# A change to a kernel

A Trainium2 kernel in raw Bass. Each change is traced through the code before it is run; then its result is given, and at the end why.

## The inputs

The reference program's inputs, by name, type and shape:

~~~text
x: float32 [6250, 256]
src: int32 [106250]
dst: int32 [106250]
edge_attr_256: float32 [106250, 256]
L0_gnn_Wq: float32 [256, 256]
L0_gnn_bq: float32 [256]
L0_gnn_Wk: float32 [256, 256]
L0_gnn_bk: float32 [256]
L0_gnn_Wv: float32 [256, 256]
L0_gnn_bv: float32 [256]
L0_gnn_We: float32 [256, 256]
L0_gnn_Ws: float32 [256, 256]
L0_gnn_bs: float32 [256]
L0_ffn_Wg: float32 [256, 8]
L0_ffn_bg: float32 [8]
L0_ffn_bias: float32 [8]
L0_ffn_W1: float32 [8, 256, 512]
L0_ffn_b1: float32 [8, 512]
L0_ffn_W2: float32 [8, 512, 256]
L0_ffn_b2: float32 [8, 256]
~~~

## The kernel

This version passes the check below. Parts that the changes do not touch are left out, as marked.

~~~python
from contextlib import ExitStack
import concourse.bass as bass
from concourse import mybir
F32 = mybir.dt.float32
I32 = mybir.dt.int32
ALU = mybir.AluOpType
ACT = mybir.ActivationFunctionType
AX_X = mybir.AxisListType.X
P = 128
H = 8
CH = 16
BIG = 1.0e30
PAD_DST = 1 << 20
LN_EPS = 1e-5
N_KV = 4
N_A = 4
N_W = 4
# ... lines 18 to 20 left out
def gnn_ffn(nc, x, src, dst, edge_attr, Wq, bq, Wk, bk, Wv, bv, We, Ws, bs, Wg, bg, gbias, W1, b1, W2, b2, out):
    N, D = x.shape
    E = edge_attr.shape[0]
    C = D // H
    KD = D // P
    NT = ceil_div(N, P)
    ET = ceil_div(E, P)
    NTAIL = N - (NT - 1) * P
    ETAIL = E - (ET - 1) * P
    NR = NT * P
    NCH = ceil_div(NT + ET - 1, CH)
    NCH += 1 - NCH % 2
    IT = NCH * CH
# ... lines 34 to 36 left out
    CP = C + 1
    UW = H * CP
# ... lines 39 to 42 left out
    with ExitStack() as ctx:
        def sb(name, shape, dt=F32, c=ctx):
            return c.enter_context(nc.sbuf_tensor(name, shape, dt))
        def sem(name, c=ctx):
            return c.enter_context(nc.semaphore(name))
        def counters(c, **credits):
            sems = {n: sem(n, c) for n in credits}
            def at(name, i):
                return i + (credits[name] + 1)
            def grant(eng, *names):
                for n in names:
                    eng.sem_inc(sems[n], credits[n])
            return sems, at, grant
        def dram(name, shape, dt=F32):
            return nc.dram_tensor(name, shape, dt, kind="Internal").ap()
# ... lines 58 to 61 left out
        kv_table = dram("kv_table", (NR, 2 * D))
# ... lines 63 to 67 left out
        iota_free = sb("iota_free", [P, P])
        iota_part = sb("iota_part", [P, 1])
        src_idx = sb("src_idx", [P, IT], I32)
        dst_loc = sb("dst_loc", [P, IT])
        mask = sb("mask", [P, IT])
        item_node_tile = sb("item_node_tile", [1, IT], I32)
        item_row = sb("item_row", [1, IT], I32)
        chunk_tile = sb("chunk_tile", [P, NCH])
        with ExitStack() as c1:
            def sb1(name, shape, dt=F32):
                return sb(name, shape, dt, c1)
            def ps1(name, shape):
                return c1.enter_context(nc.psum_tensor(name, shape, F32))
# ... lines 81 to 127 left out
            gathered = [sem(f"gathered_{n}", c1) for n in ("run", "src", "sel")]
# ... lines 129 to 140 left out
            def _(sp):
                with nc.allow_non_contiguous_dma(reason="the short tail row of the edge lists"):
# ... lines 143 to 157 left out
                    for b in range(IB):
                        n = rows_in(b)
                        sp.dma_start(run_table[b * P:b * P + n, :, :],
                                     run_f[0:n, b:b + 1, :].to_broadcast([n, H, P])).then_inc(run_written, 16)
                    sp.wait_ge(run_written, 16 * IB)
            @block.gpsimd
            def _(pool):
# ... lines 165 to 167 left out
                nc.gpsimd.tensor_copy(pad_run[:, :], last_dst[:, :].to_broadcast([1, P])).then_inc(pads_set, 1)
# ... lines 169 to 175 left out
                for rows, got, got_sem in ((run_rows, run_g, gathered[0]), (src_rows, src_g, gathered[1]),
                                           (sel_rows, sel_g, gathered[2])):
                    for b in range(IB):
                        n = rows_in(b)
                        nc.gpsimd.indirect_dma_start(
                            out=got[0:n, b, :], out_offset=None, in_=rows,
                            in_offset=bass.IndirectOffsetOnAxis(ap=t_idx[0:n, b:b + 1], axis=0)).then_inc(got_sem, 16)
            @block.vector
            def _(dve):
# ... lines 185 to 220 left out
                else:
                    dve.sem_inc(t_idx_ready, 1)
                if IB > nf:
                    v.tensor_scalar(t_idx[0:n, nf:IB], t_item[0:n, nf:IB], float(ET - 1), None, ALU.min).then_inc(t_idx_ready, 1)
                else:
                    dve.sem_inc(t_idx_ready, 1)
# ... lines 227 to 279 left out
        acc = sb("acc", [P, NT + 1, UW], F32, c_acc)
        def flat(ap):
            return ap.rearrange("p j d -> p (j d)")
        with ExitStack() as c2:
            def sb2(name, shape, dt=F32):
                return sb(name, shape, dt, c2)
            def ps2(name, shape):
                return c2.enter_context(nc.psum_tensor(name, shape, F32))
# ... lines 288 to 305 left out
            s, at, grant = counters(c2, loaded=0, ln_step=0, var_ready=0, sd_ready=0, xn_ready=0, xn_turned=2, xnT_ready=2,
# ... lines 307 to 317 left out
            def _(sp):
                for i, w in enumerate((Wq, Wk, Wv, Ws)):
                    sp.dma_start(w4[:, :, i * D:(i + 1) * D], w.rearrange("(k p) n -> p k n", p=P)).then_inc(s["loaded"], 16)
                for i, b in enumerate((bq, bk, bv, bs)):
                    sp.dma_start(b4[:, i * D:(i + 1) * D],
                                 b.rearrange("(o n) -> o n", o=1).to_broadcast([P, D])).then_inc(s["loaded"], 16)
# ... lines 324 to 326 left out
                def store(j, par):
                    sp.wait_ge(s["kv_out_ready"], at("kv_out_ready", j))
                    sp.dma_start(kv_table[bass.ds(j * P, P), :], kv_out[par][:, :]).then_inc(stored[par], 16)
                    sp.wait_ge(s["skip_out_ready"], at("skip_out_ready", j))
                    sp.dma_start(skip_table[bass.ds(j * P, P), :], skip_out[par][:, :]).then_inc(stored[par], 16)
# ... lines 332 to 335 left out
            def _(act):
                grant(act, "xnT_ready")
                act_pace = s["dve_pace"]
                def tile(j, par):
                    act.wait_ge(s["var_ready"], at("var_ready", j))
                    act.sem_inc(act_pace, 1)
# ... lines 342 to 347 left out
            def _(pe):
                grant(pe, "xn_turned", "projected")
# ... lines 350 to 368 left out
            def _(dve):
                v = nc.vector
                grant(dve, "q_out", "kv_out_ready", "skip_half")
# ... lines 372 to 374 left out
                def layernorm(j, par):
                    n = [0]
                    def then(ins):
# ... lines 378 to 380 left out
                        dve.sem_inc(s["dve_pace"], 1)
                    xj = flat(x_sb[:, :, :])[:, bass.ds(j * D, D)]
# ... lines 383 to 391 left out
                    assert n[0] == LN_STEPS
                    dve.wait_ge(s["xn_turned"], at("xn_turned", j - 2))
                    v.tensor_scalar(xn[par][:, :], xj, mv[:, 0:1], rstd[:, 0:1], ALU.subtract, ALU.mult).then_inc(s["xn_ready"], 1)
                def evacuate(j, par, first=False):
# ... lines 396 to 400 left out
                    v.tensor_tensor(flat(q_sb[:, :, :])[:, bass.ds(j * D, D)], ps_p[par][:, 0:D], b4[:, 0:D], ALU.add).then_inc(s["q_out"], 1)
                    dve.wait_ge(s["skip_half"], at("skip_half", j))
                    v.tensor_tensor(skip_out[par][:, :], skip_out[par][:, :], flat(x_sb[:, :, :])[:, bass.ds(j * D, D)],
# ... lines 404 to 409 left out
                pairs = (NT - 3) // 2
                with dve.Fori(0, pairs) as g:
# ... lines 412 to 415 left out
                for j in range(2 * pairs + 2, NT):
# ... lines 417 to 419 left out
        with ExitStack() as c3:
            def sb3(name, shape, dt=F32):
                return sb(name, shape, dt, c3)
            def ps3(name, shape):
                return c3.enter_context(nc.psum_tensor(name, shape, F32))
            KW = 2 * P + H
            we_sb = sb3("we_sb", [P, KD, D])
            a_ring = sb3("a_ring", [P, N_A, D])
            kv_ring = sb3("kv_ring", [P, N_KV, 2 * D])
            aT = [sb3(f"aT{i}", [P, D + P]) for i in range(2)]
            kq = [sb3(f"kq{i}", [P, D]) for i in range(2)]
            kqq = [sb3(f"kqq{i}", [P, D]) for i in range(2)]
            ve = sb3("ve", [P, 2, CH, UW])
            sel = sb3("sel", [P, 2, CH, P])
# ... lines 434 to 440 stand in the diff
            head_m = sb3("head_m", [P, 1], I32)
            pp8_i = sb3("pp8_i", [P, 1], I32)
            head = sb3("head", [P, 1])
            part8 = sb3("part8", [P, 1])
            am = sb3("am", [P, P])
            resets = sb3("resets", [P, P + 1])
            off_first = sb3("off_first", [P, P])
            off_last = sb3("off_last", [P, P])
            key_f = sb3("key_f", [P, 1])
            key_l = sb3("key_l", [P, 1])
            key_prev = sb3("key_prev", [P, 1])
# ... lines 452 to 454 left out
            diag_f = sb3("diag_f", [P, H])
# ... lines 456 to 464 left out
            node_key = sb3("node_key", [P, 1])
            pick = sb3("pick", [P, 1])
            unpick = sb3("unpick", [P, 1])
            carry = sb3("carry", [P, H])
            carry_d = sb3("carry_d", [P, H])
            carry_e = sb3("carry_e", [P, H])
            factor = sb3("factor", [P, H])
            ps_t = [ps3(f"ps_t3{i}", [P, 512]) for i in range(2)]
            ps_e = [ps3(f"ps_e{i}", [P, 512]) for i in range(2)]
            ps_u = [ps3(f"ps_u{i}", [P, 512]) for i in range(2)]
            ps_ak = ps3("ps_ak", [P, 512])
# ... lines 476 to 526 stand in the diff
                            sp.wait_ge(s["softmax_done"], at("softmax_done", c - 2))
                            sp.dma_start(run_c[par][:, :],
                                         run_table[bass.ds(c * CH, CH), :, :].rearrange("i h e -> (i h) e")).then_inc(run_loaded[par], 16)
                        row = sp.value_load(item_row[0:1, bass.ds(c * CH + i, 1)], min_val=0, max_val=E - P)
                        sp.wait_ge(s["a_turned"], at("a_turned", c * CH + (i - N_A)))
                        sp.dma_start(a_ring[:, i % N_A, :], edge_attr[bass.ds(row, P), :]).then_inc(a_loaded[i % N_A], 16)
                over_chunks(sp, load)
# ... lines 534 to 570 stand in the diff
                        elif kind == "softmax" and i == 4:
                            act.wait_ge(s["weighted"], at("weighted", (c - 2) * CH - 1))
                            act.sem_inc(s["act_pace"], 1)
# ... lines 574 to 583 stand in the diff
                grant(pe, "a_turned", "e_ready", "summed", "shifted_turned")
                pe.wait_ge(s["const_loaded"], 16)
                def turn(c, par, i):
                    pe.wait_ge(a_loaded[i % N_A], c * (16 * CH // N_A) + 16 * (i // N_A + 1))
                    pe.wait_ge(s["sel_ready"], at("sel_ready", c * CH + i))
                    pe.wait_ge(s["aT_ready"], at("aT_ready", c * CH + (i - 2)))
                    for k in range(KD):
                        t.transpose(ps_t[i % 2][:, k * P:(k + 1) * P], a_ring[:, i % N_A, k * P:(k + 1) * P], ident[:, :])
                    t.transpose(ps_t[i % 2][:, D:D + P], sel[:, par, i, :], ident[:, :]).then_inc(s["a_turned"], 1)
                def project(c, i):
                    n = pe.value_load(item_node_tile[0:1, bass.ds(c * CH + i, 1)], min_val=0, max_val=NT)
                    pe.wait_ge(s["aT_ready"], at("aT_ready", c * CH + i))
                    pe.wait_ge(s["ve_added"], at("ve_added", c * CH + (i - 2)))
                    pe.wait_ge(s["kq_ready"], at("kq_ready", c * CH + (i - 2)))
                    for k in range(KD):
                        t.matmul(ps_e[i % 2][:, 0:D], aT[i % 2][:, k * P:(k + 1) * P], we_sb[:, k, :], start=(k == 0), stop=(k == KD - 1))
# ... lines 600 to 611 stand in the diff
                            t.matmul(ps_k, ones[:, :], diag_k[:, :], start=True, stop=True)
                            pe.wait_ge(s["am_ready"], at("am_ready", c - 1))
                            t.transpose(ps_a, am[:, :], ident[:, :]).then_inc(s["am_turned"], 1)
                        elif kind == "softmax" and i == 1:
                            pe.wait_ge(s["r_ready"], at("r_ready", c - 1))
                            t.matmul(ps_r, ones[:, :], diag_r[:, :], start=True, stop=True).then_inc(s["max_spread"], 1)
                        elif kind == "softmax" and i == 3:
                            pe.wait_ge(s["f_ready"], at("f_ready", c - 1))
# ... lines 620 to 636 stand in the diff
                v.memset(max_prev[:, :], -BIG).then_inc(s["setup"], 1)
                v.memset(key_prev[:, :], -1.0).then_inc(s["setup"], 1)
                dve.wait_ge(s["iotas"], 2)
                v.tensor_scalar(head_m[:, :], head_i[:, :], H - 1, None, ALU.bitwise_and).then_inc(s["setup"], 1)
                v.tensor_copy(part8[:, :], pp8_i[:, :]).then_inc(s["setup"], 1)
# ... lines 642 to 649 stand in the diff
                                    ALU.add).then_inc(s["alpha_ready"], 1)
                def score(c, par, i):
                    e = ps_e[i % 2][:, 0:D]
                    kv = kv_ring[:, i % N_KV, :]
                    dve.wait_ge(s["e_ready"], at("e_ready", c * CH + i))
                    dve.wait_ge(kv_loaded[i % N_KV], c * (16 * CH // N_KV) + 16 * (i // N_KV + 1))
                    v.tensor_tensor(kq[i % 2][:, :], kv[:, 0:D], e, ALU.add).then_inc(s["ke_added"], 1)
                    v.tensor_tensor(by_head(ve[:, par, i, :], CP)[:, :, 0:C], by_head(kv[:, D:2 * D], C), by_head(e, C),
                                    ALU.add).then_inc(s["ve_added"], 1)
                    if i:
                        reduce(c, par, i - 1)
                    dve.wait_ge(s["ke_added"], at("ke_added", c * CH + i))
# ... lines 662 to 668 stand in the diff
                        n[0] += 1
                        ins.then_inc(s["sm_step"], 1)
                    def settle():
                        dve.wait_ge(s["sm_step"], (c - 1) * sum(SM) + (sum(SM[:part]) + n[0]))
                    run = run_c[1 - par]
                    if part == 0:
                        dve.wait_ge(s["alpha_ready"], at("alpha_ready", c * CH - 1))
                        v.scalar_tensor_tensor(out=by_head(am[:, :], H), in0=by_head(alpha[1 - par][:, :], H), scalar=SCALE,
                                               in1=mask[:, bass.ds((c - 1) * CH, CH)][:, :, None].to_broadcast([P, CH, H]),
                                               op0=ALU.mult, op1=ALU.add).then_inc(s["am_ready"], 1)
                        dve.wait_ge(run_loaded[1 - par], (c - (2 - par)) * 8 + 16)
                        step(v.tensor_scalar(key_f[:, :], run[:, 0:1], float(H), head[:, 0:1], ALU.mult, ALU.add))
                        step(v.tensor_scalar(key_l[:, :], run[:, P - 1:P], float(H), head[:, 0:1], ALU.mult, ALU.add))
                        step(v.tensor_tensor(resets[:, 1:P], run[:, 1:P], run[:, 0:P - 1], ALU.not_equal))
                        step(v.tensor_scalar(off_first[:, :], run[:, :], run[:, 0:1], -BIG, ALU.not_equal, ALU.mult))
                        step(v.tensor_scalar(off_last[:, :], run[:, :], run[:, P - 1:P], -BIG, ALU.not_equal, ALU.mult))
                        settle()
                        step(v.tensor_scalar(resets[:, 1:P], resets[:, 1:P], -BIG, None, ALU.mult))
                        step(v.tensor_scalar(diag_k[:, 0:P], ident[:, :], key_f[:, 0:1], None, ALU.mult))
                        step(v.tensor_scalar(diag_k[:, P:2 * P], ident[:, :], key_l[:, 0:1], None, ALU.mult))
                        v.tensor_scalar(diag_k[:, 2 * P:], ident[:, P - H:P], key_prev[:, 0:1], None, ALU.mult).then_inc(s["keyed"], 1)
                    elif part == 1:
                        dve.wait_ge(s["am_turned"], at("am_turned", c - 1))
                        settle()
                        step(v.tensor_tensor_scan(out=scan_f[:, :], data0=resets[:, 0:P], data1=ps_a, initial=-BIG, op0=ALU.add, op1=ALU.max))
                        settle()
                        step(v.tensor_tensor_scan(out=scan_b[:, ::-1], data0=resets[:, P:0:-1], data1=scan_f[:, ::-1], initial=-BIG,
                                                  op0=ALU.add, op1=ALU.max))
                        step(v.tensor_scalar(diag_r[:, P:2 * P], ident[:, :], scan_f[:, P - 1:P], None, ALU.mult))
                        step(v.tensor_scalar(diag_r[:, 2 * P:], ident[:, P - H:P], max_prev[:, 0:1], None, ALU.mult))
                        settle()
                        v.tensor_scalar(diag_r[:, 0:P], ident[:, :], scan_b[:, 0:1], None, ALU.mult).then_inc(s["r_ready"], 1)
                        step(v.tensor_scalar(not_f[:, :], ps_k, key_f[:, 0:1], -BIG, ALU.not_equal, ALU.mult))
                        step(v.tensor_scalar(not_l[:, :], ps_k, key_l[:, 0:1], -BIG, ALU.not_equal, ALU.mult))
                    elif part == 2:
                        step(v.tensor_copy(keys2[:, 0:1], ps_k[:, 0:1]))
                        step(v.tensor_copy(keys2[:, 1:2], ps_k[:, 2 * P:2 * P + 1]))
                        dve.wait_ge(s["max_spread"], at("max_spread", c - 1))
                        settle()
                        step(v.tensor_copy(carry[:, :], ps_r[:, 2 * P:]))
                        step(v.tensor_tensor(not_f[:, :], not_f[:, :], ps_r, ALU.add))
                        step(v.tensor_tensor(not_l[:, :], not_l[:, :], ps_r, ALU.add))
                        settle()
                        step(v.tensor_reduce(max_f[:, :], not_f[:, :], AX_X, ALU.max))
                        step(v.tensor_reduce(max_l[:, :], not_l[:, :], AX_X, ALU.max))
                        settle()
                        v.tensor_scalar(diag_f[:, :], ident[:, 0:H], max_f[:, 0:1], None, ALU.mult).then_inc(s["f_ready"], 1)
                    elif part == 3:
                        step(v.scalar_tensor_tensor(out=scan_b[:, :], in0=off_first[:, :], scalar=max_f[:, 0:1], in1=scan_b[:, :],
                                                    op0=ALU.add, op1=ALU.max))
                        step(v.tensor_tensor(same[:, :], keys2[:, 0:1], keys2[:, 1:2], ALU.is_equal))
                        step(v.tensor_scalar(node_key[:, :], chunk_tile[:, bass.ds(c - 1, 1)], float(P * H), part8[:, 0:1],
                                             ALU.mult, ALU.add))
                        settle()
                        step(v.scalar_tensor_tensor(out=off_last[:, :], in0=off_last[:, :], scalar=max_l[:, 0:1], in1=scan_b[:, :],
                                                    op0=ALU.add, op1=ALU.max))
                        step(v.tensor_scalar(pick[:, :], node_key[:, :], keys2[:, 0:1], same[:, 0:1], ALU.is_equal, ALU.mult))
                        step(v.tensor_copy(max_prev[:, :], max_l[:, :]))
                        step(v.tensor_copy(key_prev[:, :], key_l[:, :]))
                        settle()
                        dve.wait_ge(s["shifted_turned"], at("shifted_turned", c - 2))
                        v.tensor_tensor(shifted[:, :], ps_a, off_last[:, :], ALU.subtract).then_inc(s["shifted_ready"], 1)
                        step(v.tensor_scalar(unpick[:, :], pick[:, :], -1.0, 1.0, ALU.mult, ALU.add))
# ... lines 732 to 772 stand in the diff
            def sb4(name, shape, dt=F32):
                return sb(name, shape, dt, c4)
            wg_sb = sb4("wg_sb", [P, KD, NE])
            bg_sb = sb4("bg_sb", [P, NE])
            gb_sb = sb4("gb_sb", [P, NE])
            bias_sb = sb4("bias_sb", [P, NE])
            zeros = sb4("zeros", [P, 5 * D])
            skip = [sb4(f"skip{i}", [P, D]) for i in range(2)]
            den = sb4("den", [P, H])
            inv = sb4("inv", [P, H])
            att = sb4("att", [P, D])
# ... lines 784 to 796 left out
            s, at, grant = counters(c4, loaded=0, zero_set=0, zeroed=0, skip_free=2, ln_step=0, var_ready=0, sd_ready=0,
                                    xn_ready=0, xn_turned=2, xn_kept=2, xnT_ready=2, gated=2, logits_ready=2, act_pace=0, dve_pace=0,
# ... lines 799 to 801 left out
            def over_tiles4(eng, emit):
                with eng.Fori(0, NT // 2) as g:
                    emit(g * 2, 0)
                    emit(g * 2 + 1, 1)
                if NT % 2:
                    emit(NT - 1, 0)
# ... lines 808 to 810 left out
            def _(sp):
                sp.dma_start(wg_sb[:, :, :], Wg.rearrange("(k p) n -> p k n", p=P)).then_inc(s["loaded"], 16)
                sp.dma_start(bg_sb[:, :], bg.rearrange("(o n) -> o n", o=1).to_broadcast([P, NE])).then_inc(s["loaded"], 16)
                sp.dma_start(gb_sb[:, :], gbias.rearrange("(o n) -> o n", o=1).to_broadcast([P, NE])).then_inc(s["loaded"], 16)
                def load(j, par):
                    sp.wait_ge(s["skip_free"], at("skip_free", j - 2))
                    sp.dma_start(skip[par][:, :], skip_table[bass.ds(j * P, P), :]).then_inc(skip_loaded[par], 16)
# ... lines 818 to 825 left out
            def _(act):
                grant(act, "xnT_ready", "xn_kept")
                def tile(j, par):
                    act.wait_ge(s["var_ready"], at("var_ready", j))
                    act.sem_inc(s["act_pace"], 1)
                    nc.scalar.activation(sd[:, :], vp[:, :], ACT.Sqrt).then_inc(s["sd_ready"], 1)
                    act.wait_ge(s["xn_ready"], at("xn_ready", j))
                    nc.scalar.copy(flat(xn2[:, :, :])[:, bass.ds(j * UW, D)], xnc[par][:, :]).then_inc(s["xn_kept"], 1)
# ... lines 834 to 838 left out
            def _(pe):
                grant(pe, "gated", "xn_turned")
# ... lines 841 to 856 left out
            def _(dve):
                v = nc.vector
                grant(dve, "skip_free", "logits_ready")
# ... lines 860 to 863 left out
                def node_tile(j, par):
                    n = [0]
                    def then(ins):
# ... lines 867 to 869 left out
                        dve.sem_inc(s["dve_pace"], 1)
                    u = flat(acc[:, :, :])[:, bass.ds(j * UW, UW)].rearrange("p (h c) -> p h c", c=CP)
                    xj = flat(x1[:, :, :])[:, bass.ds(j * D, D)]
# ... lines 873 to 879 left out
                    dve.sem_inc(s["dve_pace"], 1)
# ... lines 881 to 904 left out
        with ExitStack() as c5:
# ... lines 906 to 954 left out
            def _(dve):
# ... lines 956 to 966 left out
                dve.sem_inc(diff_ready, 1)
# ... lines 968 to 1009 left out
        with ExitStack() as c6:
# ... lines 1011 to 1013 left out
            def _(pool):
                for j in range(NT):
                    for k in range(TOP):
                        nc.gpsimd.indirect_dma_start(
                            out=sorted_x, out_offset=bass.IndirectOffsetOnAxis(ap=slot_i[:, k, j:j + 1], axis=0),
                            in_=xn2[:, j, 0:D], in_offset=None).then_inc(scattered, 16)
                pool.wait_ge(scattered, 16 * NT * TOP)
        c_acc.close()
        with ExitStack() as c7:
# ... lines 1023 to 1037 left out
            s, at, grant = counters(c7, loaded=0, x_turned=2, tT_ready=2, h_summed=2, hid_ready=2, h_turned=2, hT_ready=2,
# ... lines 1039 to 1049 left out
            def _(sp):
                def load(b, par):
                    sp.wait_ge(s["x_turned"], at("x_turned", b - 2))
                    sp.dma_start(t_in[par][:, :], sorted_x[bass.ds(b * P, P), :]).then_inc(x_loaded[par], 16)
# ... lines 1054 to 1060 left out
                sp.dma_start(b1_sb[:, :], b1.rearrange("(o e) f -> o (e f)", o=1).to_broadcast([P, NE * F])).then_inc(s["loaded"], 16)
                sp.dma_start(b2_sb[:, :], b2.rearrange("(o e) f -> o (e f)", o=1).to_broadcast([P, NE * D])).then_inc(s["loaded"], 16)
# ... lines 1063 to 1066 left out
            def _(act):
                grant(act, "tT_ready", "hT_ready")
                def emit(b, par):
                    act.wait_ge(s["x_turned"], at("x_turned", b))
                    act.wait_ge(s["h_summed"], at("h_summed", b - 2))
                    nc.scalar.copy(tT[par][:, :], ps_t[par][:, 0:D]).then_inc(s["tT_ready"], 1)
                    act.wait_ge(s["h_turned"], at("h_turned", b))
                    act.sem_inc(s["act_pace"], 1)
                    act.wait_ge(s["y_summed"], at("y_summed", b - 2))
                    act.sem_inc(s["act_pace"], 1)
                    nc.scalar.activation(hT[par][:, :], ps_ht[par][:, :], ACT.Relu).then_inc(s["hT_ready"], 1)
                    act.wait_ge(s["y_ready"], at("y_ready", b))
                    act.dma_start(sorted_y[bass.ds(b * P, P), :], y[par][:, :]).then_inc(y_stored[par], 16)
# ... lines 1080 to 1083 left out
            def _(pe):
                t = nc.tensor
                grant(pe, "x_turned", "h_summed", "h_turned", "y_summed")
                def emit(b, par):
                    pe.wait_ge(x_loaded[par], (b - par) * 8 + 16)
                    pe.wait_ge(s["tT_ready"], at("tT_ready", b - 2))
                    for k in range(KD):
                        last = t.transpose(ps_t[par][:, k * P:(k + 1) * P], t_in[par][:, k * P:(k + 1) * P], ident[:, :])
                    last.then_inc(s["x_turned"], 1)
                    if isinstance(b, int):
                        pe.wait_ge(s["loaded"], 16 * (KD + KF + 2))
                    ex = pe.value_load(block_expert[0:1, bass.ds(b, 1)], min_val=0, max_val=NE - 1)
                    pe.wait_ge(s["tT_ready"], at("tT_ready", b))
                    pe.wait_ge(s["hid_ready"], at("hid_ready", b - 2))
                    for k in range(KD):
                        last = t.matmul(ps_h[par][:, :], tT[par][:, k * P:(k + 1) * P], w1_sb[:, k, bass.ds(ex * F, F)],
                                        start=(k == 0), stop=(k == KD - 1))
                    last.then_inc(s["h_summed"], 1)
                    pe.wait_ge(s["hid_ready"], at("hid_ready", b))
                    pe.wait_ge(s["hT_ready"], at("hT_ready", b - 2))
                    for k in range(KF):
                        last = t.transpose(ps_ht[par][:, k * P:(k + 1) * P], hid[par][:, k * P:(k + 1) * P], ident[:, :])
                    last.then_inc(s["h_turned"], 1)
                    pe.wait_ge(s["hT_ready"], at("hT_ready", b))
                    pe.wait_ge(s["y_ready"], at("y_ready", b - 2))
                    for k in range(KF):
                        last = t.matmul(ps_y[par][:, 0:D], hT[par][:, k * P:(k + 1) * P], w2_sb[:, k, bass.ds(ex * D, D)],
                                        start=(k == 0), stop=(k == KF - 1))
                    last.then_inc(s["y_summed"], 1)
                over_blocks(pe, emit)
            @block.vector
            def _(dve):
                v = nc.vector
                grant(dve, "hid_ready", "y_ready")
                dve.sem_inc(y_stored[0], 16)
                dve.sem_inc(y_stored[1], 16)
                def emit(b, par):
                    if isinstance(b, int):
                        dve.wait_ge(s["loaded"], 16 * (KD + KF + 2))
                    ex = dve.value_load(block_expert[0:1, bass.ds(b, 1)], min_val=0, max_val=NE - 1)
                    dve.wait_ge(s["h_summed"], at("h_summed", b))
                    dve.wait_ge(s["h_turned"], at("h_turned", b - 2))
                    v.tensor_tensor(hid[par][:, :], ps_h[par][:, :], b1_sb[:, bass.ds(ex * F, F)], ALU.add).then_inc(s["hid_ready"], 1)
                    dve.wait_ge(s["y_summed"], at("y_summed", b))
                    dve.wait_ge(y_stored[par], (b - par) * 8 + 16)
                    v.tensor_tensor(y[par][:, :], ps_y[par][:, 0:D], b2_sb[:, bass.ds(ex * D, D)], ALU.add).then_inc(s["y_ready"], 1)
                over_blocks(dve, emit)
        with ExitStack() as c8:
            NG = 4
# ... lines 1133 to 1137 left out
            summed = sem("out_summed", c8)
# ... lines 1139 to 1141 left out
            def _(pool):
                for j in range(NT):
                    if j >= NG:
                        pool.wait_ge(summed, j - NG + 1)
                    for k in range(TOP):
                        nc.gpsimd.indirect_dma_start(
                            out=got[k][j % NG][:, :], out_offset=None, in_=sorted_y,
                            in_offset=bass.IndirectOffsetOnAxis(ap=slot_i[:, k, j:j + 1], axis=0)).then_inc(g_loaded[j % NG], 16)
            @block.vector
            def _(dve):
                for j in range(NT):
# ... lines 1153 to 1158 left out
                    nc.vector.scalar_tensor_tensor(out=o[j % NG][:, :], in0=got[1][j % NG][:, :], scalar=gate_w[:, 1, j:j + 1],
                                                   in1=half[j % 2][:, :], op0=ALU.mult, op1=ALU.add).then_inc(summed, 1)
            @block.sync
            def _(sp):
                for j in range(NT):
                    n = P if j < NT - 1 else NTAIL
                    sp.wait_ge(summed, j + 1)
# ... lines 1166 to 1171 left out
def kernel(**inputs):
# ... lines 1173 to 1178 left out
    for name in _INS:
        a = _np.ascontiguousarray(inputs[name])
        arrays[f"in_{name}"] = a
        args.append(nc.dram_tensor(f"in_{name}", a.shape, _mybir.dt.from_np(a.dtype), kind="ExternalInput").ap())
    n, d = inputs["x"].shape
    args.append(nc.dram_tensor("out_0", (n, d), F32, kind="ExternalOutput").ap())
# ... lines 1185 to 1187 left out
~~~

## The check

Each version is built for the chip and then run in the instruction-level simulator with its race detector on. The run must end, and the outputs must be finite and agree with the reference within bounds. A version can fail by a data race, a semaphore race, a deadlock, NaN or inf, wrong values, a read of memory that it has not written, or a refusal by the build. The simulator fills memory that was never written with NaN and refuses most reads of bytes that still belong to an earlier tile.

## Change 1, to the kernel above

~~~diff
--- before.py
+++ after.py
@@ -434,7 +434,7 @@
             alpha = [sb3(f"alpha{i}", [P, P]) for i in range(2)]
             w_ring = sb3("w_ring", [P, N_W, UW])
             idx_c = sb3("idx_c", [P, 2, CH], I32)
-            loc_c = sb3("loc_c", [P, 2, CH])
+            apart = [sb3(f"apart{i}", [P, P]) for i in range(2)]
             run_c = [sb3(f"run_c{i}", [P, P]) for i in range(2)]
             ea = [sb3(f"ea{i}", [P, P]) for i in range(2)]
             head_i = sb3("head_i", [P, 1], I32)
@@ -476,51 +476,55 @@
             ps_rx = ps3("ps_rx", [P, 512])
             ps_a, ps_k = ps_ak[:, 0:P], ps_ak[:, P:P + KW]
             ps_r, ps_x, ps_f = ps_rx[:, 0:KW], ps_rx[:, KW:KW + P], ps_rx[:, KW + P:KW + P + H]
-            s, at, grant = counters(c3, a_turned=N_A, aT_ready=2, e_ready=2, ke_added=N_KV, ve_added=N_KV, kq_ready=2,
-                                    alpha_ready=0, sel_ready=0, weighted=2 * CH, summed=2 * CH, acc_added=2,
-                                    idx_copied=0, loc_copied=0, am_ready=0, am_turned=0, keyed=0, r_ready=0,
-                                    max_spread=0, f_ready=0, shifted_ready=0, shifted_turned=1, ea_ready=1,
-                                    carry_ready=0, carry_exp=0, softmax_done=2,
+            s, at, grant = counters(c3, a_turned=N_A, aT_ready=2, e_ready=2, ke_added=0, ve_added=N_KV, kq_ready=2,
+                                    alpha_ready=0, apart_ready=0, sel_ready=0, weighted=2 * CH, summed=2 * CH, acc_added=2,
+                                    idx_copied=0, am_ready=0, am_turned=0, keyed=0, r_ready=0,
+                                    max_spread=0, f_ready=0, shifted_ready=0, shifted_turned=1, ea_ready=0, rescaled=2,
+                                    carry_ready=0, carry_exp=0, factor_ready=0, softmax_done=2,
                                     const_loaded=0, iotas=0, setup=0, sm_step=0,
-                                    act_pace=0, pool_pace=0)
+                                    act_pace=0, pool_pace=0, softmax_pace=0)
             a_loaded = [sem(f"a_loaded{i}", c3) for i in range(N_A)]
             kv_loaded = [sem(f"kv_loaded{i}", c3) for i in range(N_KV)]
             run_loaded = [sem(f"run_loaded{i}", c3) for i in range(2)]
             block = c3.enter_context(nc.Block())
-            FIRST_SUM = 5
-            def beside(i):
-                if i < 4:
-                    return [("softmax", i)]
-                if i < FIRST_SUM:
-                    return []
-                n = CH - FIRST_SUM
-                summed_at = [range((k - FIRST_SUM) * CH // n, (k - FIRST_SUM + 1) * CH // n) for k in range(CH)]
-                out = [("softmax", 4)] if i == FIRST_SUM else []
-                out += [("weigh", m) for m in summed_at[i]]
-                if i > FIRST_SUM:
-                    out += [("add", m) for m in summed_at[i - 1]]
-                if i == CH - 1:
-                    out += [("add", m) for m in summed_at[i]]
+            FIRST_WEIGH = 8
+            LAG = dict(weigh=FIRST_WEIGH + N_KV,
+                       sum=FIRST_WEIGH + 2,
+                       add=FIRST_WEIGH + 3)
+            assert max(LAG.values()) < CH
+            SM = [8, 6, 7, 8, 0]
+            PARTS = 6
+            def plan(scores=True, softmax=True, new=True, old=True, soft_lag=0, what=None):
+                out = []
+                for i in range(CH):
+                    if scores:
+                        out.append(("score", i, 0))
+                    if softmax and 0 <= i - soft_lag < PARTS:
+                        out.append(("softmax", i - soft_lag, 1))
+                    k = i - LAG.get(what, 0)
+                    if what and k >= 0 and new:
+                        out.append((what, k, 1))
+                    elif what and k < 0 and old:
+                        out.append((what, k + CH, 2))
                 return out
-            def plan(scores, rest, lag=0):
-                out = []
-                for i in range(CH + lag):
-                    if scores and i < CH:
-                        out.append(("score", i))
-                    if rest and i >= lag:
-                        out += beside(i - lag)
-                return out
-            def over_chunks(eng, emit, lag=0):
-                emit(0, 0, plan(True, False))
-                with eng.Fori(0, (NCH - 1) // 2) as g:
-                    emit(g * 2 + 1, 1, plan(True, True, lag))
-                    emit(g * 2 + 2, 0, plan(True, True, lag))
-                emit(NCH, NCH % 2, plan(False, True))
+            def by_head(ap, width):
+                return ap.rearrange("p (h c) -> p h c", c=width)
+            def over_chunks(eng, emit, **kw):
+                emit(0, 0, plan(softmax=False, new=False, old=False, **kw))
+                emit(1, 1, plan(old=False, **kw))
+                pairs = (NCH - 2) // 2
+                with eng.Fori(0, pairs) as g:
+                    emit(g * 2 + 2, 0, plan(**kw))
+                    emit(g * 2 + 3, 1, plan(**kw))
+                for c in range(2 + 2 * pairs, NCH):
+                    emit(c, c % 2, plan(**kw))
+                emit(NCH, NCH % 2, plan(scores=False, **kw))
+                emit(NCH + 1, (NCH + 1) % 2, plan(scores=False, softmax=False, new=False, **kw))
             @block.sync
             def _(sp):
                 sp.dma_start(we_sb[:, :, :], We.rearrange("(k p) n -> p k n", p=P)).then_inc(s["const_loaded"], 16)
                 def load(c, par, steps):
-                    for kind, i in steps:
+                    for kind, i, back in steps:
                         if kind != "score":
                             continue
                         if i == 0:
@@ -534,37 +538,58 @@
             @block.gpsimd
             def _(pool):
                 g = nc.gpsimd
+                grant(pool, "weighted")
                 g.iota(pp8_i[:, :], [[1, 1]], base=0, channel_multiplier=H).then_inc(s["iotas"], 1)
                 g.iota(head_i[:, :], [[1, 1]], base=0, channel_multiplier=1).then_inc(s["iotas"], 1)
-                def gather(c, par, steps):
-                    for kind, i in steps:
-                        if kind != "score":
-                            continue
-                        if i == 0:
-                            g.tensor_copy(idx_c[:, par, :], src_idx[:, bass.ds(c * CH, CH)]).then_inc(s["idx_copied"], 1)
-                            g.tensor_copy(loc_c[:, par, :], dst_loc[:, bass.ds(c * CH, CH)]).then_inc(s["loc_copied"], 1)
-                            pool.wait_ge(s["idx_copied"], at("idx_copied", c))
-                            pool.sem_inc(s["pool_pace"], 1)
-                            pool.wait_ge(s["loc_copied"], at("loc_copied", c))
-                            pool.sem_inc(s["pool_pace"], 1)
-                        pool.wait_ge(s["summed"], at("summed", c * CH + (i - 2 * CH)))
+                def gather(c, par, i):
+                    if i == 0:
+                        g.tensor_copy(idx_c[:, par, :], src_idx[:, bass.ds(c * CH, CH)]).then_inc(s["idx_copied"], 1)
+                        pool.wait_ge(s["idx_copied"], at("idx_copied", c))
                         pool.sem_inc(s["pool_pace"], 1)
-                        g.tensor_scalar(sel[:, par, i, :], iota_free[:, :], loc_c[:, par, i:i + 1], None,
-                                        ALU.is_equal).then_inc(s["sel_ready"], 1)
-                        pool.wait_ge(s["ve_added"], at("ve_added", c * CH + (i - N_KV)))
+                    pool.wait_ge(s["ve_added"], at("ve_added", c * CH + (i - N_KV)))
+                    pool.sem_inc(s["pool_pace"], 1)
+                    g.indirect_dma_start(out=kv_ring[:, i % N_KV, :], out_offset=None, in_=kv_table,
+                                         in_offset=bass.IndirectOffsetOnAxis(ap=idx_c[:, par, i:i + 1], axis=0)
+                                         ).then_inc(kv_loaded[i % N_KV], 16)
+                def weigh(c, par, i):
+                    m = c * CH + i
+                    if i == 0:
+                        pool.wait_ge(s["ea_ready"], at("ea_ready", c))
                         pool.sem_inc(s["pool_pace"], 1)
-                        pool.wait_ge(s["ke_added"], at("ke_added", c * CH + (i - N_KV)))
-                        pool.sem_inc(s["pool_pace"], 1)
-                        g.indirect_dma_start(out=kv_ring[:, i % N_KV, :], out_offset=None, in_=kv_table,
-                                             in_offset=bass.IndirectOffsetOnAxis(ap=idx_c[:, par, i:i + 1], axis=0)
-                                             ).then_inc(kv_loaded[i % N_KV], 16)
-                over_chunks(pool, gather)
+                    pool.wait_ge(s["summed"], at("summed", m - N_W))
+                    g.tensor_tensor(by_head(w_ring[:, i % N_W, :], CP), by_head(ve[:, par, i, :], CP),
+                                    ea[par][:, i * H:(i + 1) * H][:, :, None].to_broadcast([P, H, CP]),
+                                    ALU.mult).then_inc(s["weighted"], 1)
+                def emit(c, par, steps):
+                    for kind, i, back in steps:
+                        if kind == "score":
+                            gather(c, par, i)
+                        elif kind == "weigh":
+                            weigh(c - back, (par + back) % 2, i)
+                over_chunks(pool, emit, what="weigh")
             @block.scalar
             def _(act):
-                grant(act, "aT_ready", "ea_ready")
+                grant(act, "aT_ready")
+                def select(c, par, i):
+                    act.wait_ge(s["summed"], at("summed", c * CH + (i - 2 * CH)))
+                    act.sem_inc(s["act_pace"], 1)
+                    nc.scalar.activation(apart[i % 2][:, :], iota_free[:, :], ACT.Abs, scale=-1.0,
+                                         bias=dst_loc[:, bass.ds(c * CH + i, 1)]).then_inc(s["apart_ready"], 1)
+                    act.wait_ge(s["apart_ready"], at("apart_ready", c * CH + i))
+                    act.sem_inc(s["act_pace"], 1)
+                    nc.scalar.activation(sel[:, par, i, :], apart[i % 2][:, :], ACT.Relu, scale=-1.0,
+                                         bias=1.0).then_inc(s["sel_ready"], 1)
+                AHEAD = 2
                 def emit(c, par, steps):
-                    for kind, i in steps:
+                    for kind, i, back in steps:
                         if kind == "score":
+                            if isinstance(c, int) and c == 0 and i == 0:
+                                for k in range(AHEAD):
+                                    select(c, par, k)
+                            if i + AHEAD < CH:
+                                select(c, par, i + AHEAD)
+                            elif not (isinstance(c, int) and c == NCH - 1):
+                                select(c + 1, 1 - par, i + AHEAD - CH)
                             act.wait_ge(s["a_turned"], at("a_turned", c * CH + i))
                             act.wait_ge(s["e_ready"], at("e_ready", c * CH + (i - 2)))
                             nc.scalar.copy(aT[i % 2][:, :], ps_t[i % 2][:, 0:D + P]).then_inc(s["aT_ready"], 1)
@@ -574,10 +599,11 @@
                             act.wait_ge(s["shifted_turned"], at("shifted_turned", c - 1))
                             act.sem_inc(s["act_pace"], 1)
                             nc.scalar.activation(ea[1 - par][:, :], ps_x, ACT.Exp).then_inc(s["ea_ready"], 1)
+                        elif kind == "softmax" and i == 5:
                             act.wait_ge(s["carry_ready"], at("carry_ready", c - 1))
                             act.sem_inc(s["act_pace"], 1)
                             nc.scalar.activation(carry_e[:, :], carry_d[:, :], ACT.Exp).then_inc(s["carry_exp"], 1)
-                over_chunks(act, emit)
+                over_chunks(act, emit, soft_lag=2)
             @block.tensor
             def _(pe):
                 t = nc.tensor
@@ -600,12 +626,14 @@
                     t.matmul(ps_e[i % 2][:, D:2 * D], aT[i % 2][:, D:D + P], flat(q_sb[:, :, :])[:, bass.ds(n * D, D)],
                              start=True, stop=True).then_inc(s["e_ready"], 1)
                 def emit(c, par, steps):
-                    for kind, i in steps:
+                    for kind, i, back in steps:
                         if kind == "score":
-                            if i == 0:
+                            if isinstance(c, int) and c == 0 and i == 0:
                                 turn(c, par, 0)
                             if i + 1 < CH:
                                 turn(c, par, i + 1)
+                            elif not (isinstance(c, int) and c == NCH - 1):
+                                turn(c + 1, 1 - par, 0)
                             project(c, i)
                         elif kind == "softmax" and i == 0:
                             pe.wait_ge(s["keyed"], at("keyed", c - 1))
@@ -620,17 +648,17 @@
                             t.matmul(ps_f, ones[:, :], diag_f[:, :], start=True, stop=True)
                             pe.wait_ge(s["shifted_ready"], at("shifted_ready", c - 1))
                             t.transpose(ps_x, shifted[:, :], ident[:, :]).then_inc(s["shifted_turned"], 1)
-                        elif kind == "weigh":
-                            m = (c - 1) * CH + i
+                        elif kind == "sum":
+                            m = (c - back) * CH + i
                             pe.wait_ge(s["weighted"], at("weighted", m))
                             pe.wait_ge(s["acc_added"], at("acc_added", m - 2))
-                            t.matmul(ps_u[i % 2][:, 0:UW], sel[:, 1 - par, i, :], w_ring[:, i % N_W, :],
+                            t.matmul(ps_u[i % 2][:, 0:UW], sel[:, (par + back) % 2, i, :], w_ring[:, i % N_W, :],
                                      start=True, stop=True).then_inc(s["summed"], 1)
-                over_chunks(pe, emit, lag=1)
+                over_chunks(pe, emit, what="sum", soft_lag=2)
             @block.vector
             def _(dve):
                 v = nc.vector
-                grant(dve, "ke_added", "ve_added", "kq_ready", "weighted", "acc_added", "softmax_done")
+                grant(dve, "ve_added", "kq_ready", "acc_added", "rescaled", "softmax_done")
                 v.memset(acc[:, :, :], 0.0).then_inc(s["setup"], 1)
                 v.memset(ve[:, :, :, :], 1.0).then_inc(s["setup"], 1)
                 v.memset(resets[:, :], 0.0).then_inc(s["setup"], 1)
@@ -642,8 +670,6 @@
                 dve.wait_ge(s["setup"], 7)
                 v.tensor_copy(head[:, :], head_m[:, :]).then_inc(s["setup"], 1)
                 dve.wait_ge(s["setup"], 8)
-                def by_head(ap, width):
-                    return ap.rearrange("p (h c) -> p h c", c=width)
                 def reduce(c, par, i):
                     dve.wait_ge(s["kq_ready"], at("kq_ready", c * CH + i))
                     v.tensor_reduce(alpha[par][:, i * H:(i + 1) * H], by_head(kqq[i % 2][:, :], C), AX_X,
@@ -662,7 +688,6 @@
                     v.tensor_tensor(kqq[i % 2][:, :], kq[i % 2][:, :], ps_e[i % 2][:, D:2 * D], ALU.mult).then_inc(s["kq_ready"], 1)
                     if i == CH - 1:
                         reduce(c, par, i)
-                SM = [8, 6, 7, 8, 2]
                 def softmax(c, par, part):
                     n = [0]
                     def step(ins):
@@ -732,41 +757,36 @@
                     else:
                         dve.wait_ge(s["ea_ready"], at("ea_ready", c - 1))
                         v.tensor_tensor(carry_d[:, :], carry[:, :], ps_f, ALU.subtract).then_inc(s["carry_ready"], 1)
-                        dve.wait_ge(s["carry_exp"], at("carry_exp", c - 1))
-                        step(v.tensor_scalar(factor[:, :], carry_e[:, :], pick[:, 0:1], unpick[:, 0:1], ALU.mult, ALU.add))
-                        n0 = dve.value_load(item_node_tile[0:1, bass.ds((c - 1) * CH, 1)], min_val=0, max_val=NT)
-                        a = by_head(flat(acc[:, :, :])[:, bass.ds(n0 * UW, UW)], CP)
-                        settle()
-                        dve.wait_ge(s["acc_added"], at("acc_added", (c - 1) * CH - 1))
-                        step(v.tensor_tensor(a, a, factor[:, :, None].to_broadcast([P, H, CP]), ALU.mult))
-                        settle()
                         dve.sem_inc(s["softmax_done"], 1)
                     assert n[0] == SM[part], (part, n[0])
-                def weigh(c, par, i):
-                    m = (c - 1) * CH + i
-                    dve.wait_ge(s["ea_ready"], at("ea_ready", c - 1))
-                    dve.wait_ge(s["summed"], at("summed", m - N_W))
-                    v.tensor_tensor(by_head(w_ring[:, i % N_W, :], CP), by_head(ve[:, 1 - par, i, :], CP),
-                                    ea[1 - par][:, i * H:(i + 1) * H][:, :, None].to_broadcast([P, H, CP]),
-                                    ALU.mult).then_inc(s["weighted"], 1)
+                def rescale(c):
+                    dve.wait_ge(s["carry_exp"], at("carry_exp", c))
+                    v.tensor_scalar(factor[:, :], carry_e[:, :], pick[:, 0:1], unpick[:, 0:1], ALU.mult, ALU.add).then_inc(s["factor_ready"], 1)
+                    n0 = dve.value_load(item_node_tile[0:1, bass.ds(c * CH, 1)], min_val=0, max_val=NT)
+                    a = by_head(flat(acc[:, :, :])[:, bass.ds(n0 * UW, UW)], CP)
+                    dve.wait_ge(s["factor_ready"], at("factor_ready", c))
+                    dve.wait_ge(s["acc_added"], at("acc_added", c * CH - 1))
+                    v.tensor_tensor(a, a, factor[:, :, None].to_broadcast([P, H, CP]), ALU.mult).then_inc(s["rescaled"], 1)
+                    dve.wait_ge(s["rescaled"], at("rescaled", c))
+                    dve.sem_inc(s["softmax_pace"], 1)
                 def add(c, i):
-                    m = (c - 1) * CH + i
+                    m = c * CH + i
                     n = dve.value_load(item_node_tile[0:1, bass.ds(m, 1)], min_val=0, max_val=NT)
                     a = flat(acc[:, :, :])[:, bass.ds(n * UW, UW)]
                     dve.wait_ge(s["summed"], at("summed", m))
                     dve.wait_ge(s["acc_added"], at("acc_added", m - 1))
                     v.tensor_tensor(a, a, ps_u[i % 2][:, 0:UW], ALU.add).then_inc(s["acc_added"], 1)
                 def emit(c, par, steps):
-                    for kind, i in steps:
+                    for kind, i, back in steps:
                         if kind == "score":
                             score(c, par, i)
-                        elif kind == "softmax":
+                        elif kind == "softmax" and i < len(SM):
                             softmax(c, par, i)
-                        elif kind == "weigh":
-                            weigh(c, par, i)
-                        else:
-                            add(c, i)
-                over_chunks(dve, emit)
+                        elif kind == "add":
+                            if i == 0:
+                                rescale(c - back)
+                            add(c - back, i)
+                over_chunks(dve, emit, what="add")
         x1 = q_sb
         xn2 = acc
         with ExitStack() as c4:
~~~

### Trace

1. Hunks in order.
   - `loc_c` goes and `apart` (two [P,P]) arrives.
   - Counters: `ke_added` and `ea_ready` drop to credit 0; `apart_ready`, `rescaled`, `factor_ready` and `softmax_pace` appear.
   - `plan` and `over_chunks` become lagged: weigh 12, sum 10, add 11, two drain emits, `soft_lag`.
   - Pool: the sel build goes; `weigh` arrives.
   - ACT: `select` builds `sel`, two items ahead; the carry exp becomes part 5.
   - PE: `turn` crosses chunks; sum reads `sel[:, (par + back) % 2]`.
   - DVE: `SM` last entry is 0; `rescale` is separate; `add` takes its own chunk.

2. Plan coverage. Sum of chunk c-1 item k runs at emit c, step k+10, for k=0..5, and items 6..15 run at emit c+1, steps 0..9. Weigh has items 0..3 at steps 12..15, then 4..15 at steps 0..11. Add has items 0..4 at steps 11..15, then 5..15. With NCH=5: emits 0, 1, loop 2 and 3, tail 4 (a Python int), then 5 and 6. Emit 6 finishes chunk 4's old items. `NCH += 1 - NCH % 2` keeps NCH odd, so NCH-1 is always the int tail and the `c == NCH - 1` guards fire. Every item is handled once.

3. Credits. `ea_ready` at c needs c+1, and ACT gives one per chunk. `ke_added` is now waited only at nonnegative items. `weighted` is granted 32 by Pool. ACT waits `(c-2)*CH-1`: 16 for c=1, 32 for c=2, 48 for c=3. The last is chunk 0's final weigh, the previous user of that `ea` slot. `rescaled` at c needs c+3 with 2 granted. No wait misses its grant.

4. `SM`: part 0 has 5+3=8 steps, part 1 has 6, part 2 has 7, part 3 has 8, part 4 none. The settle base is 29 per chunk, matching the increments now that both old part-4 steps are gone.

5. Does `select` starve `turn`? PE step i turns i+1, and ACT selected i+1 at step i-1. The prologue selects 0 and 1. At step 15 PE turns (c+1,0), selected by ACT at step 14. `select(c,i)` waits for `summed` of (c-2,i), at PE emit c step i-6 (or emit c-1 step i+10), while ACT is at step i-2. The order is strictly backwards, and that same wait protects the old `sel` slot.

6. `apart` is double buffered on one queue. Relu of item i waits `apart_ready` for i, closing the read-after-write. Item i+2 overwrites the slot after ACT has waited on `apart_ready` for i+1, an instruction queued behind the Relu of i. The Trainium skill's PSUM page states that ScalarE queues are strict FIFO, so the reader stays ahead of that writer.

7. Values: |dst - iota|, then relu(1 - that), gives 1 exactly for equal integers and 0 otherwise; a large pad gives 0. `iota_free` and `dst_loc` belong to the outer context and are filled in an earlier block. The bias is a [P,1] column at a register offset, where old Pool code used a static `loc_c` column. The ScalarE page allows a [P,1] pointer bias, but the Trainium skill does not say whether its address may come from a register. This remains open as a possible refusal.

8. Softmax deadlock check, emit c.
   - DVE step 1 part 1 waits `am_turned`, which PE gives at step 2 after `project(2)`; that needs `kq_ready(0)` and `ve_added(0)`, already issued.
   - DVE step 2 part 2 waits `max_spread`, given at PE step 3. PE's step-2 sum in front needs item 8 weighed at Pool step 4, hence `ve_added(0)`, and item 6 added at DVE step 1. Both are earlier.
   - DVE step 4 part 4 waits `ea_ready` from ACT step 6. ACT needs `a_turned(6)` (PE step 5), `e_ready(4)`, and `select(8)` (PE sum at step 2), then `shifted_turned` (PE step 5, after `project(5)` with `kq_ready(3)`). DVE finished score 3 and part 3 before part 4.
   - PE's step-4 sum needs DVE's add at step 3, also before.

   No cycle.

9. Steady lags. A PE sum at step s needs Pool step s+2, whose gather needs `ve_added(s-2)`. A DVE add at s needs the PE sum at s-1. `acc_added(m-2)` needs the DVE add at s-1. At step 11, `rescale` needs `carry_exp` from ACT step 7, and add 0 needs the PE sum at step 10, hence Pool step 12 and `ve_added(8)`. All have been issued. At wrap, PE step 15 needs Pool's next-chunk step 1 and `ve_added(c,13)`. The drain emits lack scores and keep only these edges.

10. `ve` now has a foreign reader. DVE `score(c,i)` overwrites what Pool's weigh of (c-2,i) read. What orders it? DVE waits `e_ready(c,i)`. Before that projection PE executed the sum of (c-2,i), with `wait_ge(s["weighted"], at("weighted", m))`: at emit c step i-6, or in emit c-1 for i<6. The overwrite is closed through PE. Pool's read of new `ve` is covered by `ea_ready` at item 0, which follows `shifted`, hence all alphas of that chunk.

11. `kv_ring` lost its `ke_added` wait. The gather waits `ve_added(i-4)`; the key add sits immediately before the value add on DVE's FIFO, and the VectorE page has the next operation start only once the pipe empties. Kept code relies on the same order: PE reads all of `diag_k` after `keyed`, which only its last slice raises. Both reads precede the gather.

12. `w_ring`: Pool waits `summed(m-4)` and PE waits `weighted(m)`. `idx_c`'s old gathers have been consumed by way of `ve_added`, and the new copy is waited on. `weigh` operands are SBUF only, so GpSimd can access them.

13. Rescale. `pick` and `unpick` from part 3 precede `carry_d`, whose `carry_ready` leads to `carry_exp`, which rescale waits on. `factor` is read after `factor_ready`. `acc` is multiplied after `acc_added(c*CH-1)`, and add 0 follows `rescaled`. The next chunk's part 3 and ACT's next `carry_e` write come after step 11. Old items 5..15 are added at steps 0..10, so running-maximum order holds.

14. PSUM. DVE reads `ps_f` after `ea_ready`, so after ACT's read of `ps_x` in that bank. PE rewrites `ps_rx` only after `r_ready`, later on DVE. `ps_t`, `ps_e` and `ps_u` alternate under unchanged waits. `run_c` reloads after `softmax_done`, behind settled reads. Space grows 1024-128=896 bytes per partition; the total cannot be formed.

15. Weighing. No certain fault was found. The riskiest new access is Pool reading `ve` while DVE refills it, closed by PE's `weighted` wait ahead of `e_ready`. The register-offset bias is the leftover doubt and would appear as a build refusal. The forecast is a pass.

Verdict before the run: it passes the check (chance of passing: 75 in 100).

### Result

The version passed the check.

## Why change 1 passed

A near version deadlocked:

~~~text
DeadlockException: Deadlock detected!
simulate(): machine quiescent with 6 timeline(s) still parked — deadlock:
  Core 0: PL waits for DVE, DVE waits for ACT, ACT waits for PL.
  The program has branches, so an instruction said to be still to come may never run.
  Core 0: PL is stuck at I-2264 (EventSemaphore, just before kernel.py:550): ve_added (Sem139) is 25 and must be >= 26. DVE I-6948 (TensorTensor, kernel.py:682) would add 1, but comes 4 instructions after I-6943, where DVE is stuck; 58 more instructions would add to it.
[cut]
~~~

From that version to this one:

~~~diff
--- before.py
+++ after.py
@@ -539,4 +539,5 @@
             def _(pool):
                 g = nc.gpsimd
+                grant(pool, "weighted")
                 g.iota(pp8_i[:, :], [[1, 1]], base=0, channel_multiplier=H).then_inc(s["iotas"], 1)
                 g.iota(head_i[:, :], [[1, 1]], base=0, channel_multiplier=1).then_inc(s["iotas"], 1)
~~~

The likeliest break is in `weighted`. `at` adds the declared credit, here `weighted=2 * CH`, so a wait on item m asks for m+33. The 32 must be put there by some engine. The change moves `weigh` from DVE to Pool, drops `"weighted"` from DVE's grant and adds `grant(pool, "weighted")`.

That line matters first at ACT's `act.wait_ge(s["weighted"], at("weighted", (c - 2) * CH - 1))`. For c=1 it asks for 16 before any weighing exists, and the 32 granted meet it.

The near version lacks only that line, and its message prints the ring: Pool waits for DVE, DVE for ACT, ACT for Pool. Pool's `ve_added` is 25 of 26. That is 4 granted plus 21 items, so chunk 1's items 0 to 4 were added. The 26 belongs to the gather of chunk 1 item 9, three steps before Pool's first weigh at step 12.

The message does not print the ACT and DVE waits. Likely ACT stands at the wait for 16, before the Exp that raises `ea_ready`, and DVE in part 4 at `at("ea_ready", c - 1)`, just after score 4.

The rule comes from the code: a credit counted by `at` must be granted by some engine that does not need that wait to pass first. The message confirms the ring.

The trace in hindsight. The forecast was right. Step 3 decided it: "`weighted` is granted 32 by Pool", with the waits 16, 32 and 48, which recount correctly. Step 8's list of what ACT step 6 needs leaves out that `weighted` wait; step 3 supplies it.

Step 11 is false in "the next operation start only once the pipe empties". The VectorE page adds that a next op which is not held starts earlier. The order of the two `kv_ring` reads therefore rests on the in-order queue.

Step 7's doubt about a bias column at a register offset is settled for the build and the simulator; on a chip it is not run. Steps 7 and 13 take the contents of `iota_free`, `dst_loc` and the running order of nodes from left-out lines.

To carry over. When a semaphore's producer moves to another engine and its waits include a starting credit, check that some engine still grants that credit, and evaluate the first wait on it before any real increment.
